# A change to a kernel

A Trainium2 kernel in Tile for eight cores. Each change is traced through the code before it is run; then its result is given, and at the end why.

## The inputs

From the reference program:

~~~python
kernel_name = 'mk_sandwich_d1_jaxref_r8_cbb9bd'
_drawn_inputs = setup_float32
def setup_float32(seed: int=0):
    np.random.seed(seed)
    _w = jnp.asarray
    def _L0_attn_setup():
        import jax, jax.numpy as jnp
        import numpy as np
        B, S, E, H = (2, 256, 512, 32)
        D = E // H
        ROPE_BASE = 10000.0
        MASK_VAL = -66504.0
        def _rope(x, cos, sin):
            x1, x2 = jnp.split(x, 2, axis=-1)
            return jnp.concatenate([x1 * cos - x2 * sin, x2 * cos + x1 * sin], axis=-1)
        key = jax.random.key(0)
        k1, k2, k3, k4, k5 = jax.random.split(key, 5)
        return {'hidden_states': jax.random.normal(k1, (B, S, E), dtype=jnp.float32), 'qkv_w': jax.random.normal(k2, (E, 3 * E), dtype=jnp.float32) * 0.02, 'qkv_b': jax.random.normal(k3, (3 * E,), dtype=jnp.float32) * 0.02, 'out_w': jax.random.normal(k4, (E, E), dtype=jnp.float32) * 0.02, 'out_b': jax.random.normal(k5, (E,), dtype=jnp.float32) * 0.02}
    _L0_attn_in = _L0_attn_setup()
    def _L0_ffn_setup():
        import jax, jax.numpy as jnp
        import numpy as np
        H = 512
        I = 256
        E = 16
        TOPK = 4
        SI = 256
        key = jax.random.key(0)
        ks = jax.random.split(key, 9)
        s = 0.02
        return {'hidden_states': jax.random.normal(ks[0], (2, 256, H), dtype=jnp.float32), 'gate_w': jax.random.normal(ks[1], (E, H), dtype=jnp.float32) * s, 'bias': jnp.zeros((E,), dtype=jnp.float32), 'Wg': jax.random.normal(ks[2], (E, I, H), dtype=jnp.float32) * s, 'Wu': jax.random.normal(ks[3], (E, I, H), dtype=jnp.float32) * s, 'Wd': jax.random.normal(ks[4], (E, H, I), dtype=jnp.float32) * s, 'Sg': jax.random.normal(ks[5], (SI, H), dtype=jnp.float32) * s, 'Su': jax.random.normal(ks[6], (SI, H), dtype=jnp.float32) * s, 'Sd': jax.random.normal(ks[7], (H, SI), dtype=jnp.float32) * s}
    _L0_ffn_in = _L0_ffn_setup()
    _d = {'L0_attn_hidden_states': _L0_attn_in['hidden_states'], 'L0_attn_qkv_w': _L0_attn_in['qkv_w'], 'L0_attn_qkv_b': _L0_attn_in['qkv_b'], 'L0_attn_out_w': _L0_attn_in['out_w'], 'L0_attn_out_b': _L0_attn_in['out_b'], 'L0_ffn_gate_w': _L0_ffn_in['gate_w'], 'L0_ffn_bias': _L0_ffn_in['bias'], 'L0_ffn_Wg': _L0_ffn_in['Wg'], 'L0_ffn_Wu': _L0_ffn_in['Wu'], 'L0_ffn_Wd': _L0_ffn_in['Wd'], 'L0_ffn_Sg': _L0_ffn_in['Sg'], 'L0_ffn_Su': _L0_ffn_in['Su'], 'L0_ffn_Sd': _L0_ffn_in['Sd']}
    _x0 = _d['L0_attn_hidden_states']
    _d['L0_attn_hidden_states'] = jax.random.normal(jax.random.fold_in(jax.random.key(0), 1), (2, 512, 512), dtype=_x0.dtype)
    del _x0
    return _d
def setup_float32(seed=0):
    import zlib
    import numpy as np
    out = dict(_drawn_inputs(seed))
    spreads = {'L0_ffn_bias': (0.0, 0.1)}
    factors = {}
    for name, (base, spread) in spreads.items():
        noise = np.random.default_rng([zlib.crc32(name.encode()), seed]).standard_normal(out[name].shape)
        drawn = base * np.exp(spread * noise) if base else spread * noise
        out[name] = jnp.asarray(drawn.astype(out[name].dtype))
    for name, factor in factors.items():
        out[name] = (out[name] * factor).astype(out[name].dtype)
    return out
def setup_inputs():
    return {k: jnp.asarray(v).astype(jnp.bfloat16) for k, v in setup_float32(0).items()}
~~~

## The kernel

This version passes the check below. Lines that stand in the diff are not repeated here, as marked.

~~~python
import numpy as np
import ml_dtypes
from concourse import mybir
import concourse.bass as bass
AF = mybir.ActivationFunctionType
ALU = mybir.AluOpType
AX = mybir.AxisListType
BF = mybir.dt.bfloat16
F32 = mybir.dt.float32
ALL = ("core_a", "core_b", "hbm")
GROUPS = [list(range(8))]
def input_shard_spec():
    return {
        "L0_ffn_Wg": (ALL, None, None),
        "L0_ffn_Wu": (ALL, None, None),
        "L0_ffn_Wd": (ALL, None, None),
    }
def _consts():
    bf = ml_dtypes.bfloat16
# ... lines 20 to 43 stand in the diff
    x = ins["L0_attn_hidden_states"]
    Wqkv, bqkv = ins["L0_attn_qkv_w"], ins["L0_attn_qkv_b"]
    Wo, bo = ins["L0_attn_out_w"], ins["L0_attn_out_b"]
    gate_w, gbias = ins["L0_ffn_gate_w"], ins["L0_ffn_bias"]
# ... lines 48 to 189 stand in the diff
                    ps = bigt()
                    for u in range(2):
                        r = r0 + 32 * u
                        T.matmul(ps[:, u, 0:n], lhsT=qS[r:r + 32, hb, 128 * i:128 * i + 128], rhs=kF[r:r + 32, hb, 0:n],
                                 start=True, stop=False)
                    for u in range(2):
# ... lines 196 to 293 stand in the diff
            y = smt((64, 512), tag="tok")
# ... lines 295 to 329 stand in the diff
                T.matmul(lg[:], lhsT=hT[:, k, :], rhs=gwT[:, k, :], start=(k == 0), stop=False)
            for k in range(4):
                T.matmul(lg[:], lhsT=lT[:, k, :], rhs=gwT[:, k, :], start=False, stop=(k == 3))
            th = dp.tile([64, 16], F32, name="th")
            A.activation(out=th[:], in_=lg[:], func=AF.Tanh, scale=0.5)
            sg = dp.tile([64, 16], F32, name="sg")
            V.tensor_scalar(out=sg[:], in0=th[:], scalar1=0.5, scalar2=0.5, op0=ALU.mult, op1=ALU.add)
            sc = dp.tile([64, 16], F32, name="sc")
            V.tensor_tensor(out=sc[:], in0=sg[:], in1=gb[:], op=ALU.add)
            m8 = dp.tile([64, 8], F32, name="m8")
            V.max(out=m8[:], in_=sc[:])
            sm4 = dp.tile([64, 1], F32, name="sm4")
            V.reduce_sum(out=sm4[:], in_=m8[:, 0:4], axis=AX.X)
            V.tensor_scalar(out=sm4[:], in0=sm4[:], scalar1=1e-20, scalar2=None, op0=ALU.add)
            ri = dp.tile([64, 1], F32, name="ri")
            V.reciprocal(out=ri[:], in_=sm4[:])
            m4 = dp.tile([64, 8], F32, name="m4")
            V.tensor_copy(out=m4[:, 0:4], in_=m8[:, 0:4])
            V.tensor_copy(out=m4[:, 4:8], in_=m8[:, 0:1].to_broadcast([64, 4]))
            rp = dp.tile([64, 16], F32, name="rp")
            V.match_replace(out=rp[:], in_to_replace=m4[:], in_values=sc[:], imm_value=1e30)
            pk = dp.tile([64, 16], F32, name="pk")
            V.tensor_scalar(out=pk[:], in0=rp[:], scalar1=1e29, scalar2=ri[:, 0:1], op0=ALU.is_ge, op1=ALU.mult)
            cw = dp.tile([64, 16], BF, name="cw")
            V.tensor_tensor(out=cw[:], in0=pk[:], in1=sc[:], op=ALU.mult)
            cp = smt((16, 64), BF, tag="tok")
# ... lines 356 to 425 stand in the diff
                cc.wait_inc(recv, inc, acquire=[fin[:]])
# ... lines 427 to 442 stand in the diff
~~~

## The check

Each version is built for the chip and then run in the instruction-level simulator with its race detector on. The run must end, and the outputs must be finite and agree with the reference within bounds. A version can fail by a data race, a semaphore race, a deadlock, NaN or inf, wrong values, a read of memory that it has not written, or a refusal by the build. The simulator fills memory that was never written with NaN and refuses most reads of bytes that still belong to an earlier tile. Tile gives a tile its slot at its first write; tiles of one tag take their slots in the order in which the code first writes them, while other ready work may be reordered; a deadlock over slots is found when the kernel is built.

## Change 1, to the kernel above

~~~diff
--- before.py
+++ after.py
@@ -20,24 +20,28 @@
     ident = np.eye(128, dtype=np.float32)
     p = np.arange(128)
     mask = np.where(p[None, :] > p[:, None], -66504.0, 0.0)
-    comb = ((p[:, None] // 32 == p[None, :] // 32) & (p[None, :] % 32 < 16)
-            & (p[:, None] % 16 == p[None, :] % 32))
     row0 = np.zeros((128, 128))
     row0[0, :] = 1.0
-    cb = np.concatenate([ident, mask, comb, row0], axis=1).astype(bf)
+    keep = (p[None, :] >= p[:, None]).astype(np.float32)
+    ind = (p[:, None] // 32 == np.arange(4)[None, :]).astype(np.float32)
+    d = p % 32
+    mats = []
+    for hb in range(2):
+        head = 4 * hb + p // 32
+        spread = ((p[:, None] == (16 * head + d)[None, :]) & (d < 16)[None, :]).astype(np.float32)
+        src = np.where(d < 8, 16 * head + d + 8, 16 * head + d - 8)
+        turn = ((p[:, None] == src[None, :]) & (d < 16)[None, :]) * np.where(d < 8, -1.0, 1.0)[None, :]
+        mats += [spread, turn]
+    cb = np.concatenate([ident, mask, row0, keep] + mats + [ind], axis=1).astype(bf)
     half = 8
     inv = (1.0 / np.float32(10000.0) ** (np.arange(half, dtype=np.float32) / np.float32(half))).astype(np.float32)
     ang = np.arange(512, dtype=np.float32)[:, None] * inv[None, :]
     cos, sin = np.cos(ang).T, np.sin(ang).T
-    tab = np.zeros((128, 513), dtype=np.float32)
-    for r in range(128):
-        c = r % 32
-        tab[r, :512] = 0.5 * (cos[c % 8] if c < 16 else sin[c % 8] * (-1.0 if c < 24 else 1.0))
-    tab[:, 512] = np.where(p % 32 == 16, -1.0, 0.0)
-    sel = np.zeros((2, 256))
-    sel[0, :128] = 1.0
-    sel[1, 128:] = 1.0
-    return cb, tab.astype(np.float32), sel.astype(bf)
+    tab = np.zeros((128, 1025), dtype=np.float32)
+    tab[:, 0:512] = 0.5 * cos[p % 8]
+    tab[:, 512:1024] = 0.5 * sin[p % 8]
+    tab[:, 1024] = np.where(p % 32 == 16, -1.0, 0.0)
+    return cb, tab.astype(np.float32)
 def kernel(tc, ins, outs):
     nc = tc.nc
     V, A, P, T = nc.vector, nc.scalar, nc.gpsimd, nc.tensor
@@ -48,142 +52,177 @@
     Wg, Wu, Wd = ins["L0_ffn_Wg"], ins["L0_ffn_Wu"], ins["L0_ffn_Wd"]
     Sg, Su, Sd = ins["L0_ffn_Sg"], ins["L0_ffn_Su"], ins["L0_ffn_Sd"]
     out = outs[0]
-    cb_np, tab_np, sel_np = _consts()
+    cb_np, tab_np = _consts()
     cb_d = nc.inline_tensor(cb_np, name="cbf")
     tab_d = nc.inline_tensor(tab_np, name="tabf")
-    sel_d = nc.inline_tensor(sel_np, name="self")
     pid_s = nc.sync.partition_id()
-    pid_a = nc.scalar.partition_id()
     b4 = nc.sync.snap((pid_s // 4) * 4)
     own = nc.sync.snap(pid_s)
-    hg_a = nc.scalar.snap((pid_a % 4) * 128)
+    hg = nc.sync.snap((pid_s % 4) * 128)
     with tc.sbuf_pool(name="w", bufs=1) as wp, tc.sbuf_pool(name="k", bufs=1) as kp, \
             tc.sbuf_pool(name="d", bufs=2) as dp, tc.psum_pool(name="big", bufs=2) as big, \
-            tc.psum_pool(name="sm", bufs=2) as sm:
+            tc.psum_pool(name="sm", bufs=1) as sm:
         def bigt():
             return big.tile([128, 2, 512], F32, name="bigt")
         def smt(shape=(128, 512), dt=F32, tag="att"):
             return sm.tile(list(shape), dt, name="ps_" + tag, tag=tag, bufs=2 if tag == "att" else 1)
-        cb = wp.tile([128, 512], BF, name="cb")
-        tab = wp.tile([128, 513], F32, name="tab")
-        sel = wp.tile([2, 256], BF, name="sel")
-        xb = wp.tile([128, 4, 512], BF, name="xb")
+        cb = wp.tile([128, 1028], BF, name="cb")
+        tab = wp.tile([128, 1025], F32, name="tab")
+        xb = wp.tile([128, 4, 512], BF, name="xb", tag="r0")
         wq = wp.tile([128, 4, 3, 128], BF, name="wq")
         bq = wp.tile([1, 3, 128], BF, name="bq")
+        wgn = wp.tile([128, 2, 2, 512], BF, name="wgn")
+        wun = wp.tile([128, 2, 2, 512], BF, name="wun")
+        wdn = wp.tile([128, 2, 4, 256], BF, name="wdn")
+        wo = wp.tile([128, 4, 512], BF, name="wo")
+        bo_s = wp.tile([128, 512], BF, name="bo_s")
+        xo = wp.tile([64, 2, 512], BF, name="xo")
+        gw = wp.tile([16, 512], BF, name="gw")
+        gb = wp.tile([64, 16], BF, name="gb")
+        sgn = wp.tile([128, 2, 512], BF, name="sgn")
+        sun = wp.tile([128, 2, 512], BF, name="sun")
+        sdn = wp.tile([128, 4, 256], BF, name="sdn")
+        nc.scalar.dma_start(out=cb[:], in_=cb_d[:])
+        nc.scalar.dma_start(out=tab[:], in_=tab_d[:])
         xr = x.rearrange("b (q p) e -> p (b q) e", p=128)
         for q in range(4):
             nc.sync.dma_start(out=xb[:, q, :], in_=xr[:, bass.ds(b4 + q, 1), :])
         wr = Wqkv.rearrange("(k p) (s c) -> p k s c", p=128, s=3)
         br = bqkv.rearrange("(o s c) -> o s c", o=1, s=3)
         for s in range(3):
-            nc.scalar.dma_start(out=wq[:, :, s, :], in_=wr[:, :, s, bass.ds(hg_a, 128)])
-        nc.scalar.dma_start(out=bq[:], in_=br[:, :, bass.ds(hg_a, 128)])
-        nc.gpsimd.dma_start(out=cb[:], in_=cb_d[:])
-        nc.gpsimd.dma_start(out=tab[:], in_=tab_d[:])
-        nc.gpsimd.dma_start(out=sel[:], in_=sel_d[:])
-        ident, mask, comb, row0 = cb[:, 0:128], cb[:, 128:256], cb[:, 256:384], cb[:, 384:512]
-        ones = wp.tile([1, 128], BF, name="ones")
-        V.memset(ones[:], 1.0)
-        mh = wp.tile([128, 4], F32, name="mh")
-        V.memset(mh[:], -0.5)
-        wo = wp.tile([128, 4, 512], BF, name="wo")
+            nc.sync.dma_start(out=wq[:, :, s, :], in_=wr[:, :, s, bass.ds(hg, 128)])
+        nc.sync.dma_start(out=bq[:], in_=br[:, :, bass.ds(hg, 128)])
+        for e in range(2):
+            nc.sync.dma_start(out=wgn[:, e], in_=Wg[e].rearrange("(i p) h -> p i h", p=128))
+            nc.sync.dma_start(out=wun[:, e], in_=Wu[e].rearrange("(i p) h -> p i h", p=128))
+            nc.sync.dma_start(out=wdn[:, e], in_=Wd[e].rearrange("(k p) i -> p k i", p=128))
+        V.memset(bo_s[:], 0.0)
         nc.sync.dma_start(out=wo[:], in_=Wo.rearrange("(k p) n -> p k n", p=128))
-        bo_s = wp.tile([128, 512], BF, name="bo_s")
-        P.memset(bo_s[:], 0.0)
         nc.sync.dma_start(out=bo_s[0:1, :], in_=bo.rearrange("(o c) -> o c", o=1))
-        xo = wp.tile([64, 2, 512], BF, name="xo")
         xor = x.rearrange("b (h s j) e -> b j h s e", h=2, s=8)
         for b in range(2):
             for h in range(2):
                 nc.sync.dma_start(out=xo[32 * b:32 * b + 32, h, :], in_=xor[b, :, h, bass.ds(own, 1), :])
-        gw = wp.tile([16, 512], BF, name="gw")
         nc.sync.dma_start(out=gw[:], in_=gate_w[:, :])
-        gb = wp.tile([64, 16], BF, name="gb")
         nc.sync.dma_start(out=gb[:], in_=gbias[:].partition_broadcast(64))
-        wgn = wp.tile([128, 2, 2, 512], BF, name="wgn")
-        wun = wp.tile([128, 2, 2, 512], BF, name="wun")
-        wdn = wp.tile([128, 2, 4, 256], BF, name="wdn")
-        sgn = wp.tile([128, 2, 512], BF, name="sgn")
-        sun = wp.tile([128, 2, 512], BF, name="sun")
-        sdn = wp.tile([128, 4, 256], BF, name="sdn")
-        nc.sync.dma_start(out=wgn[:], in_=Wg.rearrange("e (i p) h -> p e i h", p=128))
-        nc.sync.dma_start(out=wun[:], in_=Wu.rearrange("e (i p) h -> p e i h", p=128))
-        nc.sync.dma_start(out=wdn[:], in_=Wd.rearrange("e (k p) i -> p e k i", p=128))
         nc.sync.dma_start(out=sgn[:], in_=Sg.rearrange("(i p) h -> p i h", p=128))
         nc.sync.dma_start(out=sun[:], in_=Su.rearrange("(i p) h -> p i h", p=128))
         nc.sync.dma_start(out=sdn[:], in_=Sd.rearrange("(k p) i -> p k i", p=128))
-        def ln_stats(src_list, n, name):
-            p = src_list[0].shape[0]
-            st = kp.tile([p, n, 6], F32, name=name + "_st")
-            mv = kp.tile([p, n, 2], F32, name=name + "_mv")
-            ve = kp.tile([p, n], F32, name=name + "_ve")
-            rs = kp.tile([p, n], F32, name=name + "_rs")
-            for i, s in enumerate(src_list):
-                V.bn_stats(out=st[:, i, :], in_=s)
-                V.bn_aggr(out=mv[:, i, :], in_=st[:, i, :])
-            V.tensor_scalar(out=ve[:], in0=mv[:, :, 1], scalar1=1e-5, scalar2=None, op0=ALU.add)
-            P.tensor_tensor(out=rs[:], in0=ve[:], in1=mh[:p, :n], op=ALU.pow)
+        ident, mask, row0, keep = (cb[:, 128 * i:128 * i + 128] for i in range(4))
+        spread = (cb[:, 512:640], cb[:, 768:896])
+        turn = (cb[:, 640:768], cb[:, 896:1024])
+        ind = cb[:, 1024:1028]
+        ones = wp.tile([1, 128], BF, name="ones")
+        V.memset(ones[:], 1.0)
+        warm = wp.tile([128, 512], BF, name="warm", tag="cwb0")
+        V.memset(warm[:], 0.0)
+        wps = smt(tag="tok")
+        for _ in range(12):
+            T.matmul(wps[:], lhsT=warm[:, 0:128], rhs=warm[:], start=True, stop=True)
+        def ln_stats(src, name):
+            p = src.shape[0]
+            st = kp.tile([p, 6], F32, name=name + "_st")
+            mv = kp.tile([p, 2], F32, name=name + "_mv")
+            rs = kp.tile([p, 1], F32, name=name + "_rs")
+            V.bn_stats(out=st[:], in_=src)
+            V.bn_aggr(out=mv[:], in_=st[:])
+            P.tensor_scalar(out=rs[:], in0=mv[:, 1:2], scalar1=1e-5, scalar2=-0.5, op0=ALU.add, op1=ALU.pow)
             return mv, rs
-        xn = wp.tile([128, 4, 512], BF, name="xn")
-        xnT = wp.tile([128, 4, 512], BF, name="xnT")
-        for qq in range(2):
-            mv, rs = ln_stats([xb[:, 2 * qq + i, :] for i in range(2)], 2, f"ln1_{qq}")
-            for i in range(2):
-                q = 2 * qq + i
-                V.tensor_scalar(out=xn[:, q, :], in0=xb[:, q, :], scalar1=mv[:, i, 0:1], scalar2=rs[:, i:i + 1],
-                                op0=ALU.subtract, op1=ALU.mult)
-                tp = smt((128, 4, 128), BF)
-                for e in range(4):
-                    T.transpose(tp[:, e, :], xn[:, q, 128 * e:128 * e + 128], ident)
-                A.copy(out=xnT[:, :, 128 * q:128 * q + 128], in_=tp[:])
-        w2 = wp.tile([128, 4, 2, 8, 32], BF, name="w2")
-        b2 = wp.tile([1, 2, 8, 32], BF, name="b2")
+        xn = wp.tile([128, 4, 512], BF, name="xn", tag="r1")
+        xnT = wp.tile([128, 4, 512], BF, name="xnT", tag="r2")
+        stats = [ln_stats(xb[:, q, :], f"ln1_{q}") for q in range(4)]
+        for q in range(4):
+            mv, rs = stats[q]
+            V.tensor_scalar(out=xn[:, q, :], in0=xb[:, q, :], scalar1=mv[:, 0:1], scalar2=rs[:, 0:1],
+                            op0=ALU.subtract, op1=ALU.mult)
+            tp = smt((128, 4, 128), BF)
+            for e in range(4):
+                T.transpose(tp[:, e, :], xn[:, q, 128 * e:128 * e + 128], ident)
+            A.copy(out=xnT[:, :, 128 * q:128 * q + 128], in_=tp[:])
+        bc = wp.tile([128, 2], F32, name="bc")
+        bps = smt((128, 130), tag="tok")
         for s in range(2):
-            for (w_, d_) in ((wq[:, :, s, :].rearrange("p k (h c) -> p k h c", c=16), w2[:, :, s]),
-                             (bq[:, s:s + 1, :].rearrange("p k (h c) -> p k h c", c=16), b2[:, s:s + 1])):
-                eng = V
-                eng.tensor_copy(out=d_[:, :, :, 0:16], in_=w_)
-                eng.tensor_copy(out=d_[:, :, :, 24:32], in_=w_[:, :, :, 0:8])
-                eng.tensor_copy(out=d_[:, :, :, 16:24], in_=w_[:, :, :, 8:16])
-        bc = wp.tile([128, 4], F32, name="bc")
-        bps = smt((128, 132))
-        for s in range(2):
-            for hb in range(2):
-                T.matmul(bps[:, 2 * s + hb:2 * s + hb + 1], lhsT=b2[:, s, 4 * hb:4 * hb + 4, :].rearrange("p h c -> p (h c)"),
-                         rhs=ones[:, 0:1], start=True, stop=True)
-        T.matmul(bps[:, 4:132], lhsT=ones[:], rhs=bq[:, 2, :], start=True, stop=True)
-        V.tensor_copy(out=bc[:], in_=bps[:, 0:4])
+            T.matmul(bps[:, s:s + 1], lhsT=bq[:, s, :], rhs=ones[:, 0:1], start=True, stop=True)
+        T.matmul(bps[:, 2:130], lhsT=ones[:], rhs=bq[:, 2, :], start=True, stop=True)
+        V.tensor_copy(out=bc[:], in_=bps[:, 0:2])
         bvb = wp.tile([128, 128], F32, name="bvb")
-        V.tensor_copy(out=bvb[:], in_=bps[:, 4:132])
+        V.tensor_copy(out=bvb[:], in_=bps[:, 2:130])
         qS = wp.tile([128, 2, 512], BF, name="qS")
-        qF = wp.tile([128, 2, 512], BF, name="qF")
         kF = wp.tile([128, 2, 512], BF, name="kF")
         vE = wp.tile([128, 4, 8, 17], BF, name="vE")
         V.memset(vE[:], 1.0)
-        for hb in range(2):
-            for s in range(2):
-                ps = bigt()
-                for k in range(4):
-                    T.matmul(ps[:, 0, :], lhsT=w2[:, k, s, 4 * hb:4 * hb + 4, :].rearrange("p h c -> p (h c)"),
-                             rhs=xnT[:, k, :], start=(k == 0), stop=(k == 3))
-                pr = dp.tile([128, 512], BF, name="pr")
-                V.scalar_tensor_tensor(out=pr[:], in0=ps[:, 0, :], scalar=bc[:, 2 * s + hb:2 * s + hb + 1], in1=tab[:, 0:512],
+        ab = wp.tile([128, 2, 2], F32, name="ab")
+        for s in (1, 0):
+            ps = smt()
+            for k in range(4):
+                T.matmul(ps[:], lhsT=wq[:, k, s, :], rhs=xnT[:, k, :], start=(k == 0), stop=(k == 3))
+            pc = dp.tile([128, 2, 512], BF, name="pc")
+            for c in range(2):
+                V.scalar_tensor_tensor(out=pc[:, c, :], in0=ps[:], scalar=bc[:, s:s + 1], in1=tab[:, 512 * c:512 * c + 512],
                                        op0=ALU.add, op1=ALU.mult)
-                T.matmul(ps[:, 1, :], lhsT=comb, rhs=pr[:], start=True, stop=True)
+            rp = bigt()
+            for hb in range(2):
+                T.matmul(rp[:, hb, :], lhsT=spread[hb], rhs=pc[:, 0, :], start=True, stop=False)
+                T.matmul(rp[:, hb, :], lhsT=turn[hb], rhs=pc[:, 1, :], start=False, stop=True)
                 if s == 0:
-                    A.copy(out=qS[:, hb, :], in_=ps[:, 1, :])
+                    A.copy(out=qS[:, hb, :], in_=rp[:, hb, :])
                 else:
-                    A.activation(out=kF[:, hb, :], in_=ps[:, 1, :], func=AF.Identity, bias=tab[:, 512:513], scale=1.0)
+                    A.activation(out=kF[:, hb, :], in_=rp[:, hb, :], func=AF.Identity, bias=tab[:, 1024:1025], scale=1.0)
         for t in range(4):
             ps = smt()
             for k in range(4):
                 T.matmul(ps[:, 0:128], lhsT=xnT[:, k, 128 * t:128 * t + 128], rhs=wq[:, k, 2, :], start=(k == 0), stop=(k == 3))
             V.tensor_tensor(out=vE[:, t, :, 0:16], in0=ps[:, 0:128].rearrange("p (h c) -> p h c", c=16),
                             in1=bvb[:].rearrange("p (h c) -> p h c", c=16), op=ALU.add)
-        mx = wp.tile([128, 4, 256], BF, name="mx")
-        P.memset(mx[:], 0.0)
         def attention(hf):
-            for i in (2 * hf, 2 * hf + 1):
+            cx = dp.tile([128, 2, 8, 16], BF, name=f"cx{hf}", bufs=1)
+            for pr in range(4):
+                hb, r0 = pr // 2, 64 * (pr % 2)
+                q1 = 256 * hf + 256
+                tiles = [[(2 * hf, 0, 256 * hf), (2 * hf + 1, 256, 256 * hf + 128)]]
+                if hf:
+                    tiles.insert(0, [(0, 0, 256), (1, 256, 256)])
+                pts = {}
+                for ti, blocks in enumerate(tiles):
+                    w = blocks[-1][1] + q1 - blocks[-1][2]
+                    ps = bigt()
+                    for j, c, q0 in blocks:
+                        for u in range(2):
+                            r = r0 + 32 * u
+                            T.matmul(ps[:, u, c:c + q1 - q0], lhsT=kF[r:r + 32, hb, 128 * j:128 * j + 128],
+                                     rhs=qS[r:r + 32, hb, q0:q1], start=True, stop=True)
+                    diag = blocks[0][0] == 2 * hf
+                    pt = dp.tile([128, 2, 512], BF, name="ptd" if diag else "pto")
+                    A.activation(out=pt[:, :, 0:w], in_=ps[:, :, 0:w], func=AF.Exp)
+                    for j, c, q0 in blocks:
+                        pts[j] = (pt, c, q0)
+                    if diag:
+                        for u in range(2):
+                            dg = pt[:, u, :].rearrange("p (a c) -> p a c", c=256)[:, :, 0:128]
+                            V.scalar_tensor_tensor(out=dg, in0=dg, scalar=3e38,
+                                                   in1=keep.unsqueeze(1).to_broadcast([128, 2, 128]), op0=ALU.min, op1=ALU.mult)
+                pv = smt((128, 2, 2, 17))
+                for u in range(2):
+                    for i in range(2):
+                        nj = 2 * hf + i + 1
+                        for j in range(nj):
+                            pt, c, q0 = pts[j]
+                            c += 256 * hf + 128 * i - q0
+                            T.matmul(pv[:, i, u, :], lhsT=pt[:, u, c:c + 128], rhs=vE[:, j, 2 * pr + u, :],
+                                     start=(j == 0), stop=(j == nj - 1))
+                rc = dp.tile([128, 2, 2], F32, name="rc")
+                V.reciprocal(out=rc[:], in_=pv[:, :, :, 16])
+                V.tensor_tensor(out=cx[:, :, 2 * pr:2 * pr + 2, :], in0=pv[:, :, :, 0:16],
+                                in1=rc[:].unsqueeze(3).to_broadcast([128, 2, 2, 16]), op=ALU.mult)
+            cps = smt((128, 2, 128), BF)
+            for i in range(2):
+                T.transpose(cps[:, i, :], cx[:, i, :, :].rearrange("p h c -> p (h c)"), ident)
+            V.tensor_copy(out=cT[hf][:], in_=cps[:].rearrange("p i (s c) -> p (i s) c", c=32))
+        cT = [wp.tile([128, 8, 32], BF, name=f"cT{h}") for h in range(2)]
+        def subtract_max():
+            mx = wp.tile([128, 4, 256], BF, name="mx", tag="wq")
+            V.memset(mx[:], 0.0)
+            for i in range(4):
                 n = 128 * (i + 1)
                 for pr in range(4):
                     hb, r0 = pr // 2, 64 * (pr % 2)
@@ -196,98 +235,61 @@
                         T.matmul(ps[:, u, 128 * i:n], lhsT=ident, rhs=mask, start=False, stop=True)
                     c0 = 64 * pr + 16
                     V.tensor_reduce(out=mx[:, i, c0:c0 + 33:32], in_=ps[:, :, 0:n], axis=AX.X, op=ALU.max)
-            pm = smt((128, 2, 256))
+            pm = bigt()
             for hb in range(2):
-                for i in range(2):
-                    T.matmul(pm[:, hb, 128 * i:128 * i + 128], lhsT=mx[:, 2 * hf + i, 128 * hb:128 * hb + 128], rhs=ident,
+                for i in range(4):
+                    T.matmul(pm[:, hb, 128 * i:128 * i + 128], lhsT=mx[:, i, 128 * hb:128 * hb + 128], rhs=ident,
                              start=True, stop=True)
-            qs = slice(256 * hf, 256 * hf + 256)
-            V.tensor_tensor(out=qF[:, :, qs], in0=pm[:], in1=qS[:, :, qs], op=ALU.add)
-            pv = smt((128, 2, 8, 17))
-            for pr in range(4):
-                hb, r0 = pr // 2, 64 * (pr % 2)
-                grp = []
-                for g in range(hf + 1):
-                    diag = g == hf
-                    w = 384 if diag else 512
-                    ps = bigt()
-                    for u in range(2):
-                        r = r0 + 32 * u
-                        for jj in range(2):
-                            j = 2 * g + jj
-                            q0 = 256 * hf + (128 if diag and jj else 0)
-                            q1 = 256 * hf + 256
-                            T.matmul(ps[:, u, 256 * jj:256 * jj + q1 - q0], lhsT=kF[r:r + 32, hb, 128 * j:128 * j + 128],
-                                     rhs=qF[r:r + 32, hb, q0:q1], start=True, stop=True)
-                    pt = dp.tile([128, 2, 512], BF, name=f"pt{g}", bufs=3)
-                    A.activation(out=pt[:, :, 0:w], in_=ps[:, :, 0:w], func=AF.Exp)
-                    if diag:
-                        for u in range(2):
-                            dg = pt[:, u, :].rearrange("p (a c) -> p a c", c=256)[:, :, 0:128]
-                            P.affine_select(out=dg, in_=dg, pattern=[[0, 2], [1, 128]], compare_op=ALU.is_ge, fill=0.0,
-                                            base=0, channel_multiplier=-1)
-                    grp.append(pt)
-                for u in range(2):
-                    h = 2 * pr + u
-                    for i in range(2):
-                        nj = 2 * hf + i + 1
-                        for j in range(nj):
-                            g, jj = j // 2, j % 2
-                            c = 256 * jj + 128 * i
-                            if g == hf and jj == 1:
-                                c = 256
-                            T.matmul(pv[:, i, h, :], lhsT=grp[g][:, u, c:c + 128], rhs=vE[:, j, h, :],
-                                     start=(j == 0), stop=(j == nj - 1))
-            rc = dp.tile([128, 2, 8], F32, name="rc")
-            V.reciprocal(out=rc[:], in_=pv[:, :, :, 16])
-            cx = dp.tile([128, 2, 8, 16], BF, name="cx")
-            V.tensor_tensor(out=cx[:], in0=pv[:, :, :, 0:16], in1=rc[:].unsqueeze(3).to_broadcast([128, 2, 8, 16]), op=ALU.mult)
-            cps = smt((128, 2, 128), BF)
-            for i in range(2):
-                T.transpose(cps[:, i, :], cx[:, i, :, :].rearrange("p h c -> p (h c)"), ident)
-            cT = dp.tile([128, 8, 32], BF, name="cT")
-            V.tensor_copy(out=cT[:], in_=cps[:].rearrange("p i (s c) -> p (i s) c", c=32))
+            V.tensor_tensor(out=qS[:], in0=pm[:], in1=qS[:], op=ALU.add)
+        def send(hf):
             cr = wp.tile([128, 8, 32], BF, name=f"cr{hf}")
             with tc.collective(replica_groups=GROUPS, shared_outs=[cr[:]], sems=1, stream=f"c{hf}") as cc:
                 (recv,) = cc.sems
-                inc = cc.remote_dma_broadcast_einops(cr[:], cT[:], remote_sem=recv, rearrange="R p S c -> S p R c")
+                inc = cc.remote_dma_broadcast_einops(cr[:], cT[hf][:], remote_sem=recv, rearrange="R p S c -> S p R c")
                 cc.wait_inc(recv, inc, acquire=[cr[:]])
-            return cr
+            return cr, cc.triggers[-1]
         gwT = wp.tile([128, 4, 16], BF, name="gwT")
-        wgT = wp.tile([128, 2, 2, 4, 128], BF, name="wgT")
-        wuT = wp.tile([128, 2, 2, 4, 128], BF, name="wuT")
-        wdT = wp.tile([128, 2, 2, 512], BF, name="wdT")
         sgT = wp.tile([128, 2, 4, 128], BF, name="sgT")
         suT = wp.tile([128, 2, 4, 128], BF, name="suT")
         sdT = wp.tile([128, 2, 512], BF, name="sdT")
-        def prep_gate():
-            tp = smt((128, 4, 16), BF, tag="prep")
-            for k in range(4):
-                T.transpose(tp[:, k, :], gw[:, 128 * k:128 * k + 128], ident[0:16, 0:16])
-            V.tensor_copy(out=gwT[:], in_=tp[:])
         cnt = [0]
         def tr4(dst, srcs):
-            tp = smt((128, 4, 128), BF, tag="prep")
+            tp = smt((128, 4, 128), BF, tag="att")
             for k in range(4):
                 T.transpose(tp[:, k, :], srcs[k], ident)
             eng = V.tensor_copy if cnt[0] % 2 else A.copy
             cnt[0] += 1
             eng(out=dst, in_=tp[:])
-        def prep_shared():
+        def prep_rest():
+            tp = smt((128, 4, 16), BF, tag="att")
+            for k in range(4):
+                T.transpose(tp[:, k, :], gw[:, 128 * k:128 * k + 128], ident[0:16, 0:16])
+            V.tensor_copy(out=gwT[:], in_=tp[:])
             for (n, t_) in ((sgn, sgT), (sun, suT)):
                 for ib in range(2):
                     tr4(t_[:, ib, :, :], [n[:, ib, 128 * k:128 * k + 128] for k in range(4)])
             for ib in range(2):
                 tr4(sdT[:, ib, :].rearrange("p (k c) -> p k c", c=128), [sdn[:, k, 128 * ib:128 * ib + 128] for k in range(4)])
-        def prep_experts():
-            for e in range(2):
-                for (n, t_) in ((wgn, wgT), (wun, wuT)):
-                    for ib in range(2):
-                        tr4(t_[:, e, ib, :, :], [n[:, e, ib, 128 * k:128 * k + 128] for k in range(4)])
-            for e in range(2):
-                for ib in range(2):
-                    tr4(wdT[:, e, ib, :].rearrange("p (k c) -> p k c", c=128),
-                        [wdn[:, e, k, 128 * ib:128 * ib + 128] for k in range(4)])
+        WA = {}
+        units = [(e, nm, ib) for e in range(2) for nm in "gud" for ib in range(2)]
+        mine = {}
+        def prep_unit(n):
+            e, nm, ib = units[n]
+            m = wp.tile([128, 512], BF, name=f"m{nm}{e}{ib}")
+            src = {"g": wgn, "u": wun, "d": wdn}[nm]
+            if nm == "d":
+                srcs = [src[:, e, k, 128 * ib:128 * ib + 128] for k in range(4)]
+            else:
+                srcs = [src[:, e, ib, 128 * k:128 * k + 128] for k in range(4)]
+            tr4(m[:].rearrange("p (k c) -> p k c", c=128), srcs)
+            mine[units[n]] = m
+        def gather_unit(n):
+            every = wp.tile([128, 8, 512], BF, name="all%d%s%d" % units[n])
+            with tc.collective(replica_groups=GROUPS, shared_outs=[every[:]], sems=1, stream=f"w{n % 4}") as cc:
+                (recv,) = cc.sems
+                inc = cc.remote_dma_broadcast_einops(every[:], mine[units[n]][:], remote_sem=recv, repeat="R p c -> S p R c")
+                cc.wait_inc(recv, inc, acquire=[every[:]])
+            WA[units[n]] = every
         def tokens(hf, cr):
             cg = dp.tile([128, 4, 2, 32], BF, name="cg")
             V.tensor_copy(out=cg[:].rearrange("p k b c -> p b k c"), in_=cr[:].rearrange("p (b k) c -> p b k c", b=2))
@@ -295,35 +297,30 @@
             T.matmul(y[:], lhsT=row0[:, 0:64], rhs=bo_s[:], start=True, stop=False)
             for k in range(4):
                 T.matmul(y[:], lhsT=cg[:, k, :, :].rearrange("p b c -> p (b c)"), rhs=wo[:, k, :], start=False, stop=(k == 3))
-            mv, rs = ln_stats([y[:]], 1, f"lna{hf}")
-            xs = kp.tile([64, 512], F32, name=f"xs_{hf}")
+            mv, rs = ln_stats(y[:], f"lna{hf}")
+            xs = kp.tile([64, 512], F32, name="xs", bufs=2)
             V.scalar_tensor_tensor(out=xs[:], in0=y[:], scalar=rs[:, 0:1], in1=xo[:, hf, :], op0=ALU.mult, op1=ALU.add)
-            mv2, rs2 = ln_stats([xs[:]], 1, f"lnb{hf}")
+            mv2, rs2 = ln_stats(xs[:], f"lnb{hf}")
             hh = dp.tile([64, 512], BF, name="hh")
-            V.tensor_scalar(out=hh[:], in0=xs[:], scalar1=mv2[:, 0, 0:1], scalar2=rs2[:, 0:1], op0=ALU.subtract, op1=ALU.mult)
+            V.tensor_scalar(out=hh[:], in0=xs[:], scalar1=mv2[:, 0:1], scalar2=rs2[:, 0:1], op0=ALU.subtract, op1=ALU.mult)
             hp = smt((128, 4, 64), BF, tag="tok")
             for k in range(4):
                 T.transpose(hp[:, k, :], hh[:, 128 * k:128 * k + 128], ident[0:64, 0:64])
             hT = kp.tile([128, 4, 64], BF, name=f"hT{hf}")
             V.tensor_copy(out=hT[:], in_=hp[:])
-            hA = wp.tile([128, 8, 4, 64], BF, name=f"hA{hf}")
-            with tc.collective(replica_groups=GROUPS, shared_outs=[hA[:]], sems=1, stream=f"h{hf}") as cc:
-                (recv,) = cc.sems
-                inc = cc.remote_dma_broadcast_einops(hA[:], hT[:], remote_sem=recv, repeat="R p k c -> S p R k c")
-                cc.wait_inc(recv, inc, acquire=[hA[:]])
             nb = dp.tile([64, 2], F32, name="nb")
-            V.scalar_tensor_tensor(out=nb[:, 0:1], in0=mv2[:, 0, 0:1], scalar=-1.0, in1=rs2[:], op0=ALU.mult, op1=ALU.mult)
-            V.scalar_tensor_tensor(out=nb[:, 1:2], in0=mv[:, 0, 0:1], scalar=-1.0, in1=rs[:], op0=ALU.mult, op1=ALU.mult)
-            h2 = dp.tile([64, 512], F32, name="h2")
+            V.scalar_tensor_tensor(out=nb[:, 0:1], in0=mv2[:, 0:1], scalar=-1.0, in1=rs2[:], op0=ALU.mult, op1=ALU.mult)
+            V.scalar_tensor_tensor(out=nb[:, 1:2], in0=mv[:, 0:1], scalar=-1.0, in1=rs[:], op0=ALU.mult, op1=ALU.mult)
+            h2 = dp.tile([64, 512], F32, name="h2", bufs=1)
             A.activation(out=h2[:], in_=xs[:], func=AF.Identity, scale=rs2[:, 0:1], bias=nb[:, 0:1])
-            hl = dp.tile([64, 512], BF, name="hl")
+            hl = dp.tile([64, 512], BF, name="hl", bufs=1)
             P.tensor_tensor(out=hl[:], in0=h2[:], in1=hh[:], op=ALU.subtract)
             x1 = kp.tile([64, 512], F32, name=f"x1_{hf}")
             A.activation(out=x1[:], in_=xs[:], func=AF.Identity, bias=nb[:, 1:2], scale=1.0)
             lp = smt((128, 4, 64), BF, tag="tok")
             for k in range(4):
                 T.transpose(lp[:, k, :], hl[:, 128 * k:128 * k + 128], ident[0:64, 0:64])
-            lT = dp.tile([128, 4, 64], BF, name="lT")
+            lT = dp.tile([128, 4, 64], BF, name="lT", bufs=1)
             A.copy(out=lT[:], in_=lp[:])
             lg = smt((64, 16), tag="tok")
             for k in range(4):
@@ -356,70 +353,64 @@
             T.transpose(cp[:], cw[:], ident[0:64, 0:64])
             cwT = dp.tile([16, 64], BF, name="cwT")
             V.tensor_copy(out=cwT[:], in_=cp[:])
-            cwR = wp.tile([2, 8, 64], BF, name=f"cwR{hf}")
-            with tc.collective(replica_groups=GROUPS, shared_outs=[cwR[:]], sems=1, stream=f"g{hf}") as cc:
-                (recv,) = cc.sems
-                inc = cc.remote_dma_broadcast_einops(cwR[:], cwT[:], remote_sem=recv, rearrange="R (S a) c -> S a R c")
-                cc.wait_inc(recv, inc, acquire=[cwR[:]])
-            return x1, hT, hA, cwR
-        def shared(hf, hT):
+            cwb = wp.tile([128, 8, 2, 64], BF, name=f"cwb{hf}", tag=f"cwb{hf}")
+            for q in range(2):
+                ps = smt((128, 8, 64), tag="tok")
+                for e in range(8):
+                    ex = 8 * q + e
+                    T.matmul(ps[:, e, :], lhsT=cb[0:16, ex:ex + 1].to_broadcast([16, 128]), rhs=cwT[:], start=True, stop=True)
+                (A.copy if q else V.tensor_copy)(out=cwb[:, 4 * q:4 * q + 4].rearrange("p r a c -> p (r a) c"), in_=ps[:])
+            return x1, hT, cwb
+        def moe(hf, hT, cwb):
+            ps = bigt()
+            for gu, wT in ((0, sgT), (1, suT)):
+                for ib in range(2):
+                    for k in range(4):
+                        T.matmul(ps[:, gu, 64 * ib:64 * ib + 64], lhsT=wT[:, ib, k, :], rhs=hT[:, k, :],
+                                 start=(k == 0), stop=(k == 3))
+            sls = dp.tile([128, 128], F32, name="sls", bufs=1)
+            A.activation(out=sls[:], in_=ps[:, 0, 0:128], func=AF.Silu)
             zs = kp.tile([128, 2, 64], BF, name=f"zs{hf}")
-            ps = smt((128, 2, 2, 64), tag="prep")
+            V.tensor_tensor(out=zs[:].rearrange("p i c -> p (i c)"), in0=ps[:, 1, 0:128], in1=sls[:], op=ALU.mult)
+            f = smt(tag="f")
             for ib in range(2):
-                for gu, wT in ((0, sgT), (1, suT)):
-                    for k in range(4):
-                        T.matmul(ps[:, gu, ib, :], lhsT=wT[:, ib, k, :], rhs=hT[:, k, :], start=(k == 0), stop=(k == 3))
-            sl = dp.tile([128, 2, 64], F32, name="sl")
-            A.activation(out=sl[:], in_=ps[:, 0, :, :], func=AF.Silu)
-            V.tensor_tensor(out=zs[:], in0=ps[:, 1, :, :], in1=sl[:], op=ALU.mult)
-            return zs
-        def moe(hf, hA, cwR):
-            cwb = kp.tile([128, 2, 512], BF, name=f"cwb{hf}")
-            for e in range(2):
-                ps = smt()
-                T.matmul(ps[:], lhsT=sel[:, 128 * e:128 * e + 128], rhs=cwR[:].rearrange("p r c -> p (r c)"), start=True, stop=True)
-                A.copy(out=cwb[:, e, :], in_=ps[:])
-            z = kp.tile([128, 2, 2, 512], BF, name=f"z{hf}")
-            for e in range(2):
-                for ib in range(2):
+                T.matmul(f[0:64, :], lhsT=zs[:, ib, :], rhs=sdT[:, ib, :], start=(ib == 0), stop=False)
+            for a in range(2):
+                for g in range(2):
                     ps = bigt()
-                    for gu, wT in ((0, wgT), (1, wuT)):
-                        for k in range(4):
-                            T.matmul(ps[:, gu, :], lhsT=wT[:, e, ib, k, :], rhs=hA[:, :, k, :], start=(k == 0), stop=(k == 3))
+                    for gu in range(2):
+                        for e in range(4):
+                            for ib in range(2):
+                                w_ = WA[a, "gu"[gu], ib]
+                                c = 128 * e + 64 * ib
+                                for k in range(4):
+                                    T.matmul(ps[:, gu, c:c + 64], lhsT=w_[:, 4 * g + e, 128 * k:128 * k + 128], rhs=hT[:, k, :],
+                                             start=(k == 0), stop=(k == 3))
                     sl = dp.tile([128, 512], BF, name="slb")
                     A.activation(out=sl[:], in_=ps[:, 0, :], func=AF.Silu)
                     t = dp.tile([128, 512], BF, name="tb")
                     V.tensor_tensor(out=t[:], in0=ps[:, 1, :], in1=sl[:], op=ALU.mult)
-                    V.tensor_tensor(out=z[:, e, ib, :].rearrange("p (t r c) -> p r t c", t=4, r=8),
-                                    in0=t[:].rearrange("p (r t c) -> p r t c", r=8, t=4),
-                                    in1=cwb[:, e, :].rearrange("p (r t c) -> p r t c", r=8, t=4), op=ALU.mult)
-            po = kp.tile([128, 4, 512], BF, name=f"po{hf}")
-            for t in range(4):
-                ps = smt()
-                first = True
-                for e in range(2):
-                    for ib in range(2):
-                        T.matmul(ps[:], lhsT=z[:, e, ib, 128 * t:128 * t + 128], rhs=wdT[:, e, ib, :], start=first, stop=(e == 1 and ib == 1))
-                        first = False
-                (A.copy if t % 2 else V.tensor_copy)(out=po[:, t, :], in_=ps[:])
-            pa = wp.tile([64, 8, 512], BF, name=f"pa{hf}")
-            with tc.collective(replica_groups=GROUPS, shared_outs=[pa[:]], sems=1, stream=f"p{hf}") as cc:
-                (recv,) = cc.sems
-                inc = cc.remote_dma_broadcast_einops(pa[:], po[:], remote_sem=recv, rearrange="R (S p) t c -> S (t p) R c")
-                cc.wait_inc(recv, inc, acquire=[pa[:]])
-            return pa
-        def final(hf, pa, zs, x1):
-            f = smt((64, 512), tag="tok")
-            for ib in range(2):
-                T.matmul(f[:], lhsT=zs[:, ib, :], rhs=sdT[:, ib, :], start=(ib == 0), stop=False)
-            for r in range(8):
-                T.matmul(f[:], lhsT=ident[0:64, 0:64], rhs=pa[:, r, :], start=False, stop=(r == 7))
-            mv, rs = ln_stats([f[:]], 1, f"lnc{hf}")
-            t = dp.tile([64, 512], F32, name="tt")
-            V.tensor_scalar(out=t[:], in0=f[:], scalar1=mv[:, 0, 0:1], scalar2=rs[:, 0:1], op0=ALU.subtract, op1=ALU.mult)
+                    z = dp.tile([128, 4, 2, 64], BF, name="z")
+                    V.tensor_tensor(out=z[:], in0=t[:].rearrange("p (e i c) -> p e i c", e=4, i=2),
+                                    in1=cwb[:, 4 * g:4 * g + 4, a, :].unsqueeze(2).to_broadcast([128, 4, 2, 64]), op=ALU.mult)
+                    for ep in range(2):
+                        for ib in range(2):
+                            for o_ in range(2):
+                                e = 2 * ep + o_
+                                T.matmul(f[64 * o_:64 * o_ + 64, :], lhsT=z[:, e, ib, :], rhs=WA[a, "d", ib][:, 4 * g + e, :],
+                                         start=(o_ == 1 and a == 0 and g == 0 and ep == 0 and ib == 0),
+                                         stop=(a == 1 and g == 1 and ep == 1 and ib == 1))
+            return f
+        def final(hf, f, x1):
+            fo = dp.tile([64, 512], F32, name="fo", tag="h2", bufs=1)
+            A.copy(out=fo[:], in_=f[64:128, :])
+            fs = dp.tile([64, 512], F32, name="fs", bufs=1)
+            V.tensor_tensor(out=fs[:], in0=f[0:64, :], in1=fo[:], op=ALU.add)
+            mv, rs = ln_stats(fs[:], f"lnc{hf}")
+            V.tensor_scalar(out=fs[:], in0=fs[:], scalar1=mv[:, 0:1], scalar2=rs[:, 0:1], op0=ALU.subtract, op1=ALU.mult)
             x2 = dp.tile([64, 512], BF, name="x2")
-            V.tensor_tensor(out=x2[:], in0=t[:], in1=x1[:], op=ALU.add)
-            fin = wp.tile([64, 8, 512], BF, name=f"fin{hf}")
+            V.tensor_tensor(out=x2[:], in0=fs[:], in1=x1[:], op=ALU.add)
+            fin = wp.tile([64, 8, 512], BF, name=f"fin{hf}", tag=f"rf{hf}")
             with tc.collective(replica_groups=GROUPS, shared_outs=[fin[:]], sems=1, stream=f"f{hf}") as cc:
                 (recv,) = cc.sems
                 inc = cc.remote_dma_broadcast_einops(fin[:], x2[:], remote_sem=recv, repeat="R p c -> S p R c")
@@ -427,16 +418,41 @@
             o = out.rearrange("b (h r j) e -> b h j r e", h=2, r=8)
             for b in range(2):
                 (nc.sync if b else nc.scalar).dma_start(out=o[b, hf], in_=fin[32 * b:32 * b + 32, :, :])
-        prep_gate()
-        cr0 = attention(0)
+        for n in range(8):
+            prep_unit(n)
+            gather_unit(n)
+        attention(0)
+        for s, t_ in ((1, kF), (0, qS)):
+            for hb in range(2):
+                V.tensor_reduce(out=ab[:, s, hb:hb + 1], in_=t_[:, hb, :], axis=AX.X, op=ALU.max, apply_absolute_value=True)
+        pb = wp.tile([128, 2], BF, name="pb")
+        V.tensor_tensor(out=pb[:], in0=ab[:, 0, :], in1=ab[:, 1, :], op=ALU.mult)
+        bnd = smt((1, 8), tag="tok")
+        for hb in range(2):
+            T.matmul(bnd[:, 4 * hb:4 * hb + 4], lhsT=pb[:, hb:hb + 1], rhs=ind, start=True, stop=True)
+        okh = wp.tile([1, 8], F32, name="okh")
+        V.tensor_scalar(out=okh[:], in0=bnd[:], scalar1=60.0, scalar2=None, op0=ALU.is_le)
+        oki = wp.tile([1, 1], mybir.dt.int32, name="oki")
+        V.tensor_reduce(out=oki[:], in_=okh[:], axis=AX.X, op=ALU.min)
+        ok = nc.values_load(oki[:, 0:1], min_val=0, max_val=1)
+        with tc.If(ok == 0):
+            subtract_max()
+            attention(0)
+        cr0, trig0 = send(0)
         t0 = tokens(0, cr0)
-        cr1 = attention(1)
-        prep_experts()
-        prep_shared()
+        attention(1)
+        for n in range(8, 12):
+            prep_unit(n)
+        with tc.issue_after(trig0):
+            for n in range(8, 10):
+                gather_unit(n)
+        prep_rest()
+        cr1, trig1 = send(1)
+        with tc.issue_after(trig1):
+            for n in range(10, 12):
+                gather_unit(n)
         t1 = tokens(1, cr1)
-        zs0 = shared(0, t0[1])
-        pa0 = moe(0, t0[2], t0[3])
-        zs1 = shared(1, t1[1])
-        pa1 = moe(1, t1[2], t1[3])
-        final(0, pa0, zs0, t0[0])
-        final(1, pa1, zs1, t1[0])
+        f0 = moe(0, t0[1], t0[2])
+        final(0, f0, t0[0])
+        f1 = moe(1, t1[1], t1[2])
+        final(1, f1, t1[0])
~~~

### Trace

1. The diff in order.
 - `_consts`: `cb` becomes 1028 columns, `tab` becomes 1025 columns, and `sel` goes.
 - Setup: `hg` is on sync. The weights load through sync, and `xb`, `xn`, `xnT` have tags `r0`, `r1`, `r2`. `warm` has tag `cwb0`. `sm` has tags att (2), tok (1) and f (1).
 - `ln_stats`: one source, with the power on GpSimd by `tensor_scalar`.
 - Projection: `spread`/`turn` matmuls into `rp`; `w2`, `b2` and `qF` go.
 - `attention`: no maximum is subtracted. `subtract_max` under `tc.If(ok == 0)` is the fallback, and its `mx` has tag `wq`.
 - `send`: the collective for `cr` moves here.
 - `prep_unit`/`gather_unit`: 12 tiles `m…` and 12 tiles `all…`.
 - `tokens`: no gather of `hT`; `cwb` is built locally.
 - `moe` and `final`: all 16 experts run on own tokens. `f` has 128 partitions, and `fo` has tag `h2`.

2. Columns of `cb`: 4 × 128 + 4 × 128 + 4 = 1028, and `ind = cb[:, 1024:1028]` ends there. The four views at 0, 128, 256, 384 are ident, mask, row0, keep, the order in which they are concatenated. `mats` is spread0, turn0, spread1, turn1 at 512, 640, 768, 896, matching `spread` and `turn`. The `tab` bias sits at column 1024. These agree.

3. Does the rotation come out right? For d = 0, hb = 0, p = 0: spread picks row 0 times 0.5·cos, and turn picks row 8 with sign −1 times 0.5·sin: x1·cos − x2·sin. For d = 8: row 8 by cos and row 0 by sin with +1. Factors 0.5 on q and k give 0.25, which is 1/sqrt(16). On key rows p % 32 = 16 the bias is −1 while q is 0, so nothing is subtracted until `subtract_max` adds a maximum there. Correct.

4. PSUM: `bigt` is 2 × 2 KiB, bufs 2, so 4 banks; att 2, tok 1, f 1. All 8 banks are taken and no more.

5. Do row tiles collide? Score matmuls use rows r0 and r0 + 32, and u = 0 writes `ps[:, 0]` while u = 1 writes `ps[:, 1]`, which are two banks. The rule on row tiles in one bank is met.

6. The `f` groups. Shared matmuls open `f[0:64]` at ib = 0. Expert matmuls with o_ = 0 continue it, and o_ = 1 opens `f[64:128]` once, at a = g = ep = ib = 0. The Trainium skill's PSUM page makes the cleared zone the bank times the written quadrants, so quadrants 2 and 3 are cleared without touching 0 and 1. The last trip, a = g = ep = ib = 1, stops both. Within `ps` each 64-column group ends before the next opens, so cleared bits cost nothing.

7. Expert numbering: `ex = 8q + e`, stored as r = 4q + e//2, a = e % 2, which is expert 2r + a. `moe` reads `cwb[:, 4g:4g+4, a, :]` beside `WA[a, …][:, 4g + e, …]`. For g = 1, e = 3, a = 1 that is rank 7, expert 15. Consistent.

8. Do the many statistics tiles with bufs=1 block one another in `stats = [...]`? Their names differ (`ln1_0_mv` to `ln1_3_mv`). In the passing code `x1_0` and `x1_1` were both alive in `kp` before `final(0)`, so names separate the slots there.

9. Shared tags: `warm` is written before `cwb0` and dead after 12 matmuls. `mx` follows the last `wq` read in the V projection. `h2` is written for both halves before `fo`. No cycle appears among these.

10. Does SBUF still hold everything? Bytes per partition, pool `w`, one slot per tag:
 - `cb` 2056, `tab` 4100, `xb` 4096, `wq` 3072, `bq` 768: 14092.
 - `wgn`, `wun`, `wdn` 3 × 4096 = 12288: 26380.
 - `wo` 4096, `bo_s` 1024, `xo` 2048, `gw` 1024, `gb` 32: 34604.
 - `sgn`, `sun`, `sdn` 6144, `ones` 256: 41004.
 - `cwb0`, `cwb1` 4096, `xn`, `xnT` 8192, `bc`, `bvb` 520: 53812.
 - `qS`, `kF` 4096, `vE` 1088, `ab` 16: 59012.
 - `cT`, `cr` 4 × 512 = 2048, `gwT` 128, `sgT`, `suT`, `sdT` 6144: 67332.
 - `m…` 12 × 1024 = 12288: 79620.
 - `all…`: `[128, 8, 512]` in bf16 is 8192; 12 × 8192 = 98304: 177924.
 - `fin0`, `fin1` 2 × 8192: 194308.

11. Could some of the `all…` tiles share? `name="all%d%s%d" % units[n]` gives 12 different names and passes no tag. `r0`, `r1`, `r2`, `rf0`, `rf1` each name a single tile in the diff. Nor could they be dead early: `moe(1)` reads every `WA` entry.

12. Pool `k`: `xs` 2 × 2048, `x1` 2 × 2048, `hT` 2 × 512, `zs` 2 × 256, and ten statistics sets at 36 bytes unpadded (360): 10088. Pool `d`: `pc` 4096, `cx` 1024, `ptd`/`pto` 8192, `cg` 1024, `hh` 2048, `h2` 2048, `hl` 1024, `lT` 512, `sls` 512, `slb`/`tb`/`z` 6144, `fs` 2048, `x2` 2048: 30720, small tiles left out.

13. Sum: 194308 + 10088 + 30720 = 235116. The Trainium skill's SBUF page gives 224 KiB = 229376 active on trn2 and about 208 KiB = 212992 after the descriptor scratch. The excess is about 22,000 bytes over the usable size, and 5740 over the whole memory.

14. Would smaller partition counts help? `fin` has 64 partitions, but allocation reserves its bytes on all 128. The three pools are open together in one `with`, so they do not overlay.

15. Remaining places: `fo` copies PSUM partitions 64–127 to SBUF 0–63, both quadrant starts. GpSimd's new operands `mv` and `rs` are in SBUF, so its ban from PSUM is respected.

16. Forecast: arithmetic, rotation, accumulation and expert order hold as traced. The gathered weights, 96 KiB in twelve unshared slots, push the pools beyond the partition, and this is met on every schedule when the kernel is built. The residual doubt is whether the allocator overlays slots of dead tags, which nothing printed shows. A refusal for space is expected.

Verdict before the run: the build refuses it (chance of passing: 21 in 100).

### Result

The version was refused by the build.

~~~text
AssertionError: tensor_scalar on nc.gpsimd: op0=add and op1=pow must each be one of bypass, add, subtract, mult, max, min, is_equal, is_gt, is_ge, is_le, is_lt, the Pool engine's TENSOR_SCALAR op set (neuron-cc: NCC_IXCG966 "Instruction engine check failed (Pool)"; a bit-vector op pair is a Vector-engine-only form there, NCC_IBIR766). not_equal and the bit-vector ops run on nc.vector.tensor_scalar; divide, pow, mod and abs_max on neither engine's tensor_scalar
~~~

## Trying a fix

The message refuses op0=add with op1=pow in tensor_scalar on nc.gpsimd. The change set it off in `ln_stats`; no other printed line has the slip. A Vector add and the former Pool `tensor_tensor` pow against `mh` must return.

Steps 10 to 13 still stand: 235116 bytes against about 212,800. Dead slots must be shared: `all…` 8 to 10 with `xb`, `xn`, `xnT`; 7 with `wgn` and 11 with `wdn`, each last read by its own `prep_unit`; both `fin` with `wun`. That saves 5 × 4096 + 8192 + 4096 = 32768.

`tc.issue_after` is given `cc.triggers[-1]`, likely a wrapper without the `name` that an added edge needs. Its two blocks only order the queue, so they go and the gathers stay in place.

~~~diff
--- before.py
+++ after.py
@@ -115,4 +115,6 @@
         ones = wp.tile([1, 128], BF, name="ones")
         V.memset(ones[:], 1.0)
+        mh = wp.tile([128, 1], F32, name="mh")
+        V.memset(mh[:], -0.5)
         warm = wp.tile([128, 512], BF, name="warm", tag="cwb0")
         V.memset(warm[:], 0.0)
@@ -127,5 +129,7 @@
             V.bn_stats(out=st[:], in_=src)
             V.bn_aggr(out=mv[:], in_=st[:])
-            P.tensor_scalar(out=rs[:], in0=mv[:, 1:2], scalar1=1e-5, scalar2=-0.5, op0=ALU.add, op1=ALU.pow)
+            ve = kp.tile([p, 1], F32, name=name + "_ve")
+            V.tensor_scalar(out=ve[:], in0=mv[:, 1:2], scalar1=1e-5, scalar2=None, op0=ALU.add)
+            P.tensor_tensor(out=rs[:], in0=ve[:], in1=mh[:p, :], op=ALU.pow)
             return mv, rs
         xn = wp.tile([128, 4, 512], BF, name="xn", tag="r1")
@@ -248,5 +252,5 @@
                 inc = cc.remote_dma_broadcast_einops(cr[:], cT[hf][:], remote_sem=recv, rearrange="R p S c -> S p R c")
                 cc.wait_inc(recv, inc, acquire=[cr[:]])
-            return cr, cc.triggers[-1]
+            return cr
         gwT = wp.tile([128, 4, 16], BF, name="gwT")
         sgT = wp.tile([128, 2, 4, 128], BF, name="sgT")
@@ -285,5 +289,7 @@
             mine[units[n]] = m
         def gather_unit(n):
-            every = wp.tile([128, 8, 512], BF, name="all%d%s%d" % units[n])
+            name = "all%d%s%d" % units[n]
+            slot = {7: "wgn", 8: "r0", 9: "r1", 10: "r2", 11: "wdn"}.get(n, name)
+            every = wp.tile([128, 8, 512], BF, name=name, tag=slot)
             with tc.collective(replica_groups=GROUPS, shared_outs=[every[:]], sems=1, stream=f"w{n % 4}") as cc:
                 (recv,) = cc.sems
@@ -411,5 +417,5 @@
             x2 = dp.tile([64, 512], BF, name="x2")
             V.tensor_tensor(out=x2[:], in0=fs[:], in1=x1[:], op=ALU.add)
-            fin = wp.tile([64, 8, 512], BF, name=f"fin{hf}", tag=f"rf{hf}")
+            fin = wp.tile([64, 8, 512], BF, name=f"fin{hf}", tag="wun")
             with tc.collective(replica_groups=GROUPS, shared_outs=[fin[:]], sems=1, stream=f"f{hf}") as cc:
                 (recv,) = cc.sems
@@ -439,17 +445,15 @@
             subtract_max()
             attention(0)
-        cr0, trig0 = send(0)
+        cr0 = send(0)
         t0 = tokens(0, cr0)
         attention(1)
         for n in range(8, 12):
             prep_unit(n)
-        with tc.issue_after(trig0):
-            for n in range(8, 10):
-                gather_unit(n)
+        for n in range(8, 10):
+            gather_unit(n)
         prep_rest()
-        cr1, trig1 = send(1)
-        with tc.issue_after(trig1):
-            for n in range(10, 12):
-                gather_unit(n)
+        cr1 = send(1)
+        for n in range(10, 12):
+            gather_unit(n)
         t1 = tokens(1, cr1)
         f0 = moe(0, t0[1], t0[2])
~~~

The power uses the operand form that the passing kernel built. With 44 bytes for `mh` and the `ve` tiles, the total is 235116 + 44 − 32768 = 202392, about 10,400 under the usable size of about 212,800, which leaves room for padding. Each shared slot's earlier tile has its last use earlier in the code, so no cycle is seen, and all cores issue their gathers in one order. New risks are remote writes into reused slots and a further hidden fault in the fallback or the matmul operands. Chance of passing: 60 in 100.

The patched version read memory that it had not written, or went out of bounds.

~~~text
concourse.bass_interp.WorkerFailure: Worker process crashed during simulation: 1 (exit code 1), 2 (exit code 1), 3 (exit code 1), 4 (exit code 1), 5 (exit code 1), 6 (exit code 1), 7 (exit code 1), 8 (exit code 1)
Worker 1 raised RuntimeError: Attempt to read data for sbuf tensor gwT_305 (id: 53) accessed memory that's uninitialized
(The other workers' errors are in this exception's `raised`, and on stderr.)
~~~

### A second try, on top of the first

The run shows the first fault gone: the build took the pow pair and the pools, and a fault that they hid now shows. Worker 1's message names a read of SBUF tensor `gwT_305`, which is `gwT`, uninitialized. Its only write is the `V.tensor_copy(out=gwT[:], in_=tp[:])` in `prep_rest`. The change folded `prep_gate()`, which used to run before the first attention, into `prep_rest()`, and calls that after `t0 = tokens(0, cr0)`. `tokens(0)` reads `gwT[:, k, :]` in the logit matmuls, so the read precedes the only write in program order, and no wait can reach a later write. `prep_rest()` must stand before the first `tokens` call; it needs only loaded weights and `ident`. `sgT`, `suT` and `sdT` are first read in `moe`, and `WA` is full by then.

~~~diff
--- before.py
+++ after.py
@@ -446,4 +446,5 @@
             attention(0)
         cr0 = send(0)
+        prep_rest()
         t0 = tokens(0, cr0)
         attention(1)
@@ -452,5 +453,4 @@
         for n in range(8, 10):
             gather_unit(n)
-        prep_rest()
         cr1 = send(1)
         for n in range(10, 12):
~~~

`gwT` is now written before both `tokens` calls read it. The move adds no tile: `prep_rest` takes `att` tiles, each freed by its own copy, and reads weights that nothing overwrites, so neither PSUM banks nor SBUF bytes change. The simulator got at least to a read of `gwT` on the reporting core, so the build found no deadlock over slots, and the setup holds up to there. Still unproven are the late gathers into shared slots, the expert matmuls into two halves of `f`, and the tolerance. Chance of passing: 72 in 100.

The patched version passed the check.

The run confirms that the patched version passes the simulator's check; it was not run on a chip. The patch cures the refused power and the read of `gwT` before its write. The second try's words that "the build took the pow pair" are not exact: the build took a Vector add followed by a GpSimd `tensor_tensor` power, and the refused pair is gone. It gives up the fused `tensor_scalar` and both `tc.issue_after` blocks, so the late gathers are no longer tied behind `send`. No run tested the shared slots or the removal of those blocks alone, so neither is proven necessary.

## Why change 1 failed

The rule comes from the message: each op of a GpSimd `tensor_scalar` must be in that instruction's op set, and a legal first op does not carry the second. Before the change the add ran on Vector and the power in a GpSimd `tensor_tensor`, a form that the build accepts.

The second fault has its own rule, which the simulator's check enforces for most reads: what is read of a tile must be written, in program order, before the read. Dependencies are drawn from the accesses as the code makes them, so a later write cannot serve an earlier read. The separate `prep_gate()` call at the head of the sequence protected the gate logits; folding it into a later helper removed that.

On a chip. The build refuses this version, so no program exists and nothing reaches a chip.

The trace in hindsight. The forecast was right that the build would refuse the version, but it was reached by a wrong cause: steps 10 to 13 decided it by SBUF space, while the message names an operator pair. Step 16's "A refusal for space is expected" is false of this result. Step 15 looked at the operands' memory and did not ask whether the ops are legal. The trace also did not compare the place of `prep_rest()` with the first `tokens` call. The listed sizes recount correctly to 235116; step 10 leaves out `pb`, `okh` and `oki` in pool `w`, 40 bytes before padding. The printed runs leave the space doubt open: the patched version shares slots and fits.

To carry over. When two elementwise steps are fused into one `tensor_scalar` on GpSimd, check each of `op0` and `op1` against that instruction's own op set; a `pow` that `tensor_tensor` accepts there is refused in `tensor_scalar`, and by the message moving the `tensor_scalar` to Vector does not make `pow` legal. When a setup helper is folded into a later one, check that each tile it writes is still written before its first reader.
